# A change to a kernel

A Trainium2 kernel in raw Bass. Each change is traced through the code before it is run; then its result is given, and at the end why.

## The inputs

From the reference program:

~~~python
kernel_name = 'mk_early_fusion_d1_tok_img256_r4_c775e1'
~~~

The reference program's inputs, by name, type and shape:

~~~text
x: float32 [16, 1, 96, 96]
txt: float32 [16, 128, 64]
L0_tok_conv_w: float32 [4, 1, 2, 2]
L0_tok_conv_b: float32 [4]
L0_tok_wq: float32 [64, 64]
L0_tok_bq: float32 [64]
L0_tok_wk: float32 [64, 64]
L0_tok_bk: float32 [64]
L0_tok_wv: float32 [64, 64]
L0_tok_bv: float32 [64]
L0_tok_wo: float32 [64, 64]
L0_tok_bo: float32 [64]
L0_attn_base_phases: float32 [2048, 64]
L0_attn_Wk1: float32 [64, 64]
L0_attn_bk1: float32 [64]
L0_attn_Wk2: float32 [64, 32]
L0_attn_bk2: float32 [32]
L0_attn_Wq1: float32 [64, 64]
L0_attn_bq1: float32 [64]
L0_attn_Wq2: float32 [64, 32]
L0_attn_bq2: float32 [32]
L0_attn_Wvc: float32 [64, 64]
L0_attn_bvc: float32 [64]
L0_attn_Wvp: float32 [64, 64]
L0_attn_bvp: float32 [64]
L0_attn_Wg1: float32 [64, 16]
L0_attn_bg1: float32 [16]
L0_attn_Wg2: float32 [16, 2]
L0_attn_bg2: float32 [2]
L0_attn_ln_g: float32 [64]
L0_attn_ln_b: float32 [64]
L0_attn_Wo: float32 [64, 64]
L0_attn_bo: float32 [64]
L0_ffn_Wg: float32 [64, 8]
L0_ffn_bg: float32 [8]
L0_ffn_W1: float32 [8, 64, 256]
L0_ffn_b1: float32 [8, 256]
L0_ffn_W2: float32 [8, 256, 64]
L0_ffn_b2: float32 [8, 64]
~~~

## The kernel

This version passes the check below. Parts that the changes do not touch are left out, as marked.

~~~python
from contextlib import ExitStack
import numpy as np
import concourse.bass as bass
from concourse import mybir
F32 = mybir.dt.float32
F32R = mybir.dt.float32r
ACT = mybir.ActivationFunctionType
ALU = mybir.AluOpType
AX = mybir.AxisListType
B, IMG, D, TXT = 16, 96, 64, 128
CH = 4
PATCH = (IMG // 2) ** 2 // D
SI = CH * PATCH
SC = SI // 2
L = SI + TXT
NP = B // 2
COLS = NP * L
NWIN = COLS // 128
GW = [min(4, NWIN - g) for g in range(0, NWIN, 4)]
NG = len(GW)
E, HID = 8, 256
MCH = [(m, min(128, L - m)) for m in range(0, L, 128)]
MOFF = [0, L, 2 * L - 128]
MEND = MOFF[2] + L - 256
EPS = 1e-5
LAST_PAIR = [min(512 * g + 128 * GW[g] - 1, COLS - 1) // L for g in range(NG)]
LAST_GROUP = [(L * b + L - 1) // 512 for b in range(NP)]
TWO_PI_1 = 6.28125
TWO_PI_2 = float(np.float32(np.round((2 * np.pi - TWO_PI_1) * 2 ** 22) / 2 ** 22))
TWO_PI_3 = float(np.float32(2 * np.pi - TWO_PI_1 - TWO_PI_2))
ROUND = 1.5 * 2.0 ** 23
PI32 = 3.1415925
COL = {}
for _name, _n in [("conv_w", 16), ("conv_b", 4), ("bq", 1), ("bk", 1), ("bv", 1), ("bo", 1),
                  ("kq1", 1), ("k2", 1), ("q2", 1), ("vp", 1), ("ln_g", 1), ("ln_b", 1), ("b1", 16),
                  ("sign", 1), ("sin_scale", 1), ("sin_bias", 1), ("half_pi", 1)]:
    COL[_name] = (sum(n for _, n in COL.values()), _n)
NCOL = sum(n for _, n in COL.values())
ROW = {}
for _name, _n in [("bvc", 64), ("bo", 64), ("bg1", 16), ("wg2", 32), ("bg2", 2), ("bg", 8), ("rank", 8)]:
    ROW[_name] = (sum(n for _, n in ROW.values()), _n)
NROW = sum(n for _, n in ROW.values())
SPL = {}
for _name, _n in [("kq1", 128), ("vc", 64), ("vp", 256), ("g1", 16), ("gate", 8)]:
    SPL[_name] = (sum(n for _, n in SPL.values()), _n)
NSPL = sum(n for _, n in SPL.values())
def make_plan():
    slots = {}
    def put(slot, order, stage, i):
        slots.setdefault(slot, []).append((order, stage, i))
    for b in range(NP):
# ... lines 52 to 56 left out
    for g in range(NG):
        s = LAST_PAIR[g] + 5
        put(s, 5, "h0_t", g)
        put(s, 6, "ln1_stats", g)
        put(s + 1, 5.5, "ln1_norm", g)
        put(s + 2, 6, "xn_t", g)
        put(s + 3, 7, "mix_gate", g)
    s3 = NP + 4
    for b in range(NP):
        put(s3 + b, 8, "hidden", b)
        put(s3 + b, 9, "values", b)
        put(s3 + b + 1, 7.5, "phases", b)
    s4 = s3 + NP + 1
    for b in range(NP):
        put(s4 - 1, 20 + b, "trig", b)
        put(s4 + b, 8, "memory", b)
        put(s4 + b + 1, 9, "recall", b)
    s5 = s4 + NP + 2
    for g in range(NG):
        for e in range(E):
            put(s5 + E * g + e, 10, "expert", E * g + e)
            put(s5 + E * g + e + 1, 10.5, "expert_out", E * g + e)
        put(s5 + E * g + E + 1, 10.7, "finish", g)
    for g in range(NG):
        s = [s4 + 3, s4 + 6, s5 + 4, s5 + 12, s5 + 20][g]
        d = 1 if g < 2 else 1
        put(s, 11, "combine", g)
        put(s, 12, "ln2_stats", g)
# ... lines 85 to 93 left out
PLAN = make_plan()
def fusion_block(nc, x_a, x_b, cols_d, tokw_d, phase_d, rows_d, attw_d, spl_d, txt_d, const_d, w1_d,
                 w2_d, b2_d, sel_d, out):
    with ExitStack() as ctx:
        def sb(name, shape, dt=F32):
            return ctx.enter_context(nc.sbuf_tensor(name, shape, dt))
        def sem(name):
            return ctx.enter_context(nc.semaphore(name))
        cols = sb("cols", [128, NCOL])
        rows = sb("rows", [128, NROW])
        tokw = sb("tokw", [128, 512])
        attw = sb("attw", [128, 192])
        ident = sb("ident", [128, 128])
        mask = sb("mask", [128, MEND])
        spl_raw = sb("spl_raw", [128, NSPL])
        spl_h = sb("spl_h", [128, NSPL], F32R)
        spl_l = sb("spl_l", [128, NSPL], F32R)
        w1_h = sb("w1_h", [128, E * HID], F32R)
        w1_l = sb("w1_l", [128, E * HID], F32R)
        w2 = sb("w2", [128, 16, 64])
        b2_raw = sb("b2_raw", [32, 128])
# ... lines 115 to 118 left out
        minus_half = sb("minus_half", [128, 8])
# ... lines 120 to 124 left out
        cos_n = sb("cos_n", [128, L])
        sin_n = sb("sin_n", [128, L])
        arena = sb("arena", [128, 4, 1024])
        flat = arena[:, :, :].rearrange("p a b -> p (a b)")
        hidden_e = arena
        pix = flat[:, 0:1152].rearrange("p (v t b s) -> p v t (b s)", v=2, t=4, b=4)
        feat = flat[:, 1152:2304].rearrange("p (b c s) -> p b c s", b=NP, c=CH)
        featf = flat[:, 1152:2304].rearrange("p (b s) -> p b s", b=NP)
        w1_raw = sb("w1_raw", [128, E * HID])
        early = sb("early", [128, 2 * NP * SI])
        qs = early[:, 0:NP * SI].rearrange("p (b s) -> p b s", b=NP)
        ks = early[:, NP * SI:].rearrange("p (b s) -> p b s", b=NP)
        y = early[:, 0:4 * L].rearrange("p (n k t) -> p n k t", n=2, k=2)
        cum = early[:, 4 * L:8 * L].rearrange("p (n k t) -> p n k t", n=2, k=2)
        vs = sb("vs", [128, 4, 256])
        early_p = sb("early_p", [128, 16 * SI])
        probs = early_p[:, 0:8 * SI].rearrange("p (n k s) -> p n k s", n=2, k=4)
        probs_t = early_p[:, 8 * SI:].rearrange("p (n h s) -> p n h s", n=2, h=2)
        mem = early_p[:, 0:4 * MEND].rearrange("p (n h s) -> p n h s", n=2, h=2)
        negmax = sb("negmax", [128, 2, 4])
        rsum = sb("rsum", [128, 2, 4])
        rinv = sb("rinv", [128, 2, 4])
        mixed = sb("mixed", [128, 2, SI])
        h0s = sb("h0s", [128, NP, L])
        h0f = h0s[:, :, :].rearrange("p b l -> p (b l)")
        res = sb("res", [128, NWIN * 128])
# ... lines 151 to 161 left out
        hid = sb("hid", [128, 2, 2, L])
        trig = sb("trig", [128, 2, COLS])
        vc = sb("vc", [128, NP, 384])
        ones = sb("ones", [128, L])
# ... lines 166 to 177 left out
        lg = sb("lg", [128, 8, 8])
        eq = sb("eq", [128, 8, 8])
        k1 = sb("k1", [128, 8, 8])
        k2 = sb("k2", [128, 8, 8])
        top = sb("top", [128, 4, 8])
        dl = sb("dl", [128, NG, 8])
        tl = sb("tl", [128, NG, 8])
        wsp = sb("wsp", [128, 4, 2, 16])
        wt = sb("wt", [32, 2, 512], F32R)
        scaled = sb("scaled", [128, 2, 512])
        acc = w1_raw[:, 0:1024].rearrange("p (n c) -> p n c", n=2)
        wide = w1_raw[:, 1024:2048].rearrange("p (n c) -> p n c", n=2)
        sel_raw = comb[0:32, :, :].rearrange("p n c -> p (n c)").rearrange("p (e c) -> p e c", e=E)
        ps = ctx.enter_context(nc.psum_tensor("ps", [128, 8, 512], F32))
        ld = {n: sem("ld_" + n) for n in ("pixa", "pixb", "cols", "tokw", "phase", "rows", "attw", "spl",
                                          "txt", "ident", "mask", "w1", "w2", "b2", "sel")}
        S = {n: sem(n) for n in (
            "conv", "qk_mm", "v_mm", "qk_sb", "v_sb", "score_mm", "rowmax", "exps", "rowinv", "pnorm",
            "pt_mm", "pt_v", "pt_a", "mix_mm", "mix_sb", "tok_mm", "h0_sb",
            "ht_mm", "h0t", "xt_mm", "xhl_sb", "mg_mm", "mg_z", "mg_t", "mg_p", "res_bo", "res_1",
            "split", "w1split", "hid_mm", "hid_sb", "vp_mm", "vp_used", "vc_mm", "vc_sb", "ph_mm", "ph_sb",
            "ph_abs", "trig_sb", "cum_sb", "pos_sb", "reduced", "base_abs", "base_trig", "base_n", "consts",
            "mem_mm", "mem_sb", "rec_mm", "rec_sb", "comb_mm", "comb_sb", "ns_mm", "ns_sb",
            "ao_mm", "h1_sb", "lg_mm", "route_d", "route_t", "route_w", "wt_mm", "wt_sb", "rb_mm", "rb_sb",
            "e1_mm", "gelu", "e2_mm", "scaled_sb", "acc_sb", "stored", "small", "wide_mm", "wide_sb",
            "fin_mm", "out_sb", "vchain", "pchain", "lg_sb")}
        var_ok = [sem(f"var{k}") for k in range(3)]
        rstd_ok = [sem(f"rstd{k}") for k in range(3)]
        hl_ok = [sem(f"hl{k}") for k in range(3)]
        def col(name, i=0, lo=0, hi=128):
            c = COL[name][0] + i
            return cols[lo:hi, c:c + 1]
        def row(name):
            a, n = ROW[name]
            return rows[:, a:a + n]
        def split(part, name):
            a, n = SPL[name]
            return part[:, a:a + n]
        def blocks(ap, width=64):
            return ap.rearrange("p (k d) -> p k d", d=width)
        def spread(ap, n, width=64):
            return ap.unsqueeze(2).to_broadcast([128, n, width])
        def over(ap, n):
            return ap.unsqueeze(1).to_broadcast([128, n, ap.shape[-1]])
        def nb(g):
            return 2 * GW[g]
        def cut(g):
            return slice(512 * g, 512 * g + 128 * GW[g])
        def xt_steps(g):
            return [range(w, min(w + 2, GW[g])) for w in range(0, GW[g], 2)]
        XT_DONE = [sum(len(xt_steps(k)) for k in range(g + 1)) for g in range(NG)]
        NXT = XT_DONE[-1]
        BLK_BEFORE = [sum(nb(k) for k in range(g)) for g in range(NG)]
        block = ctx.enter_context(nc.Block())
        @block.sync
        def _(sp):
            sp.dma_start(pix[:, 0, :, :], x_a).then_inc(ld["pixa"], 16)
            sp.dma_start(tokw[:, :], tokw_d).then_inc(ld["tokw"], 16)
            sp.dma_start(pix[:, 1, :, :], x_b).then_inc(ld["pixb"], 16)
            sp.dma_start(h0s[:, :, SI:L], txt_d).then_inc(ld["txt"], 16)
            sp.dma_start(spl_raw[:, :], spl_d).then_inc(ld["spl"], 16)
            sp.dma_start(attw[:, :], attw_d).then_inc(ld["attw"], 16)
            sp.dma_start(mask[:, :], const_d[:, 128:]).then_inc(ld["mask"], 16)
            sp.dma_start(w1_raw[:, :], w1_d).then_inc(ld["w1"], 16)
# ... lines 242 to 244 left out
            for g in range(NG):
                sp.wait_ge(S["out_sb"], g + 1)
                for h in range(2):
                    dst = out[COLS * h + 512 * g:COLS * h + 512 * g + 128 * GW[g], :]
                    src = res[:, cut(g)].rearrange("p (w h d) -> p w h d", h=2, d=64)[:, :, h, :]
                    sp.dma_start(dst.rearrange("(w p) d -> p w d", p=128), src).then_inc(S["stored"], 16)
            sp.wait_ge(S["stored"], 16 * 2 * NG)
        @block.gpsimd
        def _(pool):
            steps = [0]
            def link(ins):
                steps[0] += 1
                ins.then_inc(S["pchain"], 1)
                pool.wait_ge(S["pchain"], steps[0])
            pool.memset(minus_half[:, :], -0.5)
            pool.memset(ones[:, :], 1.0).then_inc(S["consts"], 1)
            pool.wait_ge(ld["phase"], 16)
            raw = phase[:, 0, :]
            link(pool.tensor_scalar(turns[:, :], raw, float(1 / (2 * np.pi)), ROUND, ALU.mult, ALU.add))
            link(pool.tensor_scalar(turns[:, :], turns[:, :], ROUND, None, ALU.subtract))
            for part in (TWO_PI_1, TWO_PI_2, TWO_PI_3):
                link(pool.tensor_scalar(turn_part[:, :], turns[:, :], part, None, ALU.mult))
                link(pool.tensor_tensor(raw, raw, turn_part[:, :], ALU.subtract))
            pool.tensor_scalar(raw, raw, PI32, -PI32, ALU.min, ALU.max).then_inc(S["reduced"], 1)
            pool.wait_ge(S["base_trig"], 1)
            pool.tensor_tensor(cos_n[:, :], cos_p[:, :], phase[:, 1, :], ALU.mult)
# ... lines 271 to 276 left out
            def root(kind, g):
                pool.wait_ge(var_ok[kind], g + 1)
                pool.tensor_tensor(rstd[:, g % 2, 0:nb(g)], vare[:, g % 2, 0:nb(g)],
                                   minus_half[:, 0:nb(g)], ALU.pow).then_inc(rstd_ok[kind], 1)
            for stage, i in PLAN:
                if stage == "ln1_stats":
                    root(0, i)
                elif stage == "ln1_norm":
                    pool.wait_ge(hl_ok[0], i + 1)
                    pool.wait_ge(ld["rows"], 16)
                    pool.tensor_tensor(blocks(res[:, cut(i)]), blocks(res[:, cut(i)]),
                                       over(row("bo"), nb(i)), ALU.add).then_inc(S["res_bo"], 1)
                    pool.wait_ge(S["res_bo"], i + 1)
                    pool.tensor_tensor(res[:, cut(i)], res[:, cut(i)], xn[:, i % 2, 0:128 * GW[i]],
                                       ALU.add).then_inc(S["res_1"], 1)
                elif stage == "values":
                    pool.wait_ge(S["cum_sb"], i + 1)
                    link(pool.tensor_tensor(cum[:, i % 2, 0, :], cum[:, i % 2, 0, :], cos_n[:, :], ALU.mult))
                    link(pool.tensor_tensor(cum[:, i % 2, 1, :], cum[:, i % 2, 1, :], sin_n[:, :], ALU.mult))
                    pool.tensor_tensor(h0s[:, i, :], cum[:, i % 2, 0, :], cum[:, i % 2, 1, :],
                                       ALU.add).then_inc(S["pos_sb"], 1)
                elif stage == "ln2_stats":
                    root(1, i)
                elif stage == "ln3_stats":
                    root(2, i)
                elif stage == "expert_out":
                    g = i // E
                    pool.wait_ge(S["scaled_sb"], i + 1)
                    pool.wait_ge(S["rb_sb"], g + 1)
                    if i > 0:
                        pool.wait_ge(S["acc_sb"], i)
                    pool.tensor_tensor(acc[:, g % 2, 0:128 * GW[g]], acc[:, g % 2, 0:128 * GW[g]],
                                       scaled[:, i % 2, 0:128 * GW[g]], ALU.add).then_inc(S["acc_sb"], 1)
        @block.scalar
        def _(act):
# ... lines 312 to 322 left out
            for stage, i in PLAN:
                if stage == "qkv":
                    act.wait_ge(S["v_mm"], i + 1)
                    if i >= 4:
                        act.wait_ge(S["mix_mm"], i - 3)
                    act.activation(vs[0:SC, i % 4, :], ps[0:SC, 1, 0:256], ACT.Copy).then_inc(S["v_sb"], 1)
                elif stage == "scores":
                    act.wait_ge(S["rowmax"], i + 1)
# ... lines 331 to 364 left out
                elif stage == "hidden":
                    act.wait_ge(S["hid_mm"], i + 1)
                    if i >= 2:
                        act.wait_ge(S["ph_mm"], i - 1)
                    act.activation(hid[:, i % 2, :, :], ps[:, 0:2, 0:L], ACT.Tanh, bias=col("kq1"))\
                        .then_inc(S["hid_sb"], 1)
                elif stage == "phases":
                    act.wait_ge(S["ph_mm"], i + 1)
                    act.activation(trig[:, 0, L * i:L * i + L], ps[:, 2, 0:L], ACT.Tanh, bias=col("k2"))
                    act.activation(trig[:, 1, L * i:L * i + L], ps[:, 3, 0:L], ACT.Tanh, bias=col("q2"))\
                        .then_inc(S["ph_sb"], 1)
                elif stage == "trig":
                    act.wait_ge(S["ph_abs"], i + 1)
                    act.activation(trig[:, :, L * i:L * i + L], trig[:, :, L * i:L * i + L], ACT.Sin,
                                   scale=col("sin_scale"), bias=col("sin_bias")).then_inc(S["trig_sb"], 1)
                elif stage == "recall":
                    act.wait_ge(S["rec_mm"], i + 1)
                    act.activation(cons[:, L * i:L * i + L], ps[:, 4 + i % 2, 0:L], ACT.Copy)\
                        .then_inc(S["rec_sb"], 1)
                elif stage == "norm_s":
                    act.wait_ge(S["ns_mm"], i + 1)
                    if i >= 2:
                        act.wait_ge(S["ao_mm"], i - 1)
                    act.activation(ns[:, i % 2, 0:128 * GW[i]], ps[:, 6, 0:128 * GW[i]], ACT.Identity,
                                   scale=col("ln_g"), bias=col("ln_b")).then_inc(S["ns_sb"], 1)
                elif stage == "route":
                    act.wait_ge(S["route_d"], i + 1)
                    act.activation(tl[:, i, 0:nb(i)], dl[:, i, 0:nb(i)], ACT.Tanh, scale=0.5)\
                        .then_inc(S["route_t"], 1)
                elif stage == "route_bias":
                    act.wait_ge(S["wt_mm"], i + 1)
                    if i >= 2:
                        act.wait_ge(S["wide_mm"], E * (i - 1))
                    act.activation(wt[:, i % 2, 0:128 * GW[i]], ps[0:32, 6, 0:128 * GW[i]], ACT.Copy)\
                        .then_inc(S["wt_sb"], 1)
                elif stage == "expert":
                    g = i // E
                    n = 128 * GW[g]
                    for j in range(2):
                        k = 2 * i + j
                        act.wait_ge(S["e1_mm"], k + 1)
                        if i >= 2:
                            act.wait_ge(S["e2_mm"], i - 1)
                        act.activation(hidden_e[:, k % 4, 0:2 * n].rearrange("p (h t) -> p h t", h=2),
                                       ps[:, 2 * j:2 * j + 2, 0:n], ACT.Gelu, bias=col("b1", 2 * (i % E) + j))\
                            .then_inc(S["gelu"], 1)
                    act.wait_ge(S["wide_mm"], i + 1)
                    if i >= 2:
                        act.wait_ge(S["scaled_sb"], i - 1)
                    act.activation(wide[:, i % 2, 0:n], ps[:, 4 + i % 2, 0:n], ACT.Copy).then_inc(S["wide_sb"], 1)
        @block.vector
        def _(dve):
            steps = [0]
            def link(ins):
                steps[0] += 1
                ins.then_inc(S["vchain"], 1)
                dve.wait_ge(S["vchain"], steps[0])
            dve.wait_ge(ld["cols"], 16)
            for v in range(2):
                dve.wait_ge(ld["pixa" if v == 0 else "pixb"], 16)
                for tap in range(4):
                    for c in range(CH):
# ... lines 427 to 449 left out
            def small_weights():
                dve.wait_ge(ld["b2"], 16)
                dve.wait_ge(ld["sel"], 16)
                link(dve.tensor_copy(b2_h[:, :], b2_raw[:, :]))
                dve.tensor_tensor(b2_l[:, :], b2_raw[:, :], b2_h[:, :].bitcast(F32), ALU.subtract)
                dve.tensor_copy(sel[:, :, :], sel_raw).then_inc(S["small"], 1)
            def moments(kind, g, src):
                n = nb(g)
# ... lines 458 to 470 left out
            def normalise(kind, g, src, dst):
                dve.wait_ge(rstd_ok[kind], g + 1)
                for k in range(nb(g)):
                    ins = dve.tensor_scalar(dst[:, 64 * k:64 * k + 64], src[:, 64 * k:64 * k + 64],
                                            mean[:, g % 2, k:k + 1], rstd[:, g % 2, k:k + 1],
                                            ALU.subtract, ALU.mult)
                return ins
            def split_tokens(kind, g):
                n = nb(g)
                x = blocks(xn[:, g % 2, 0:64 * n])
                link(dve.tensor_copy(hl[:, g % 2, 0:n, 0, :].bitcast(F32R), x))
                dve.tensor_tensor(hl[:, g % 2, 0:n, 1, :], x, hl[:, g % 2, 0:n, 0, :], ALU.subtract)\
                    .then_inc(hl_ok[kind], 1)
            def pick(n, values, one_hot, best):
                link(dve.tensor_reduce(best, values, AX.X, ALU.max))
                link(dve.tensor_tensor(eq[:, 0:n, :], values, spread(best, n, 8), ALU.is_equal))
                link(dve.tensor_tensor(eq[:, 0:n, :], eq[:, 0:n, :], over(row("rank"), n), ALU.mult))
                link(dve.tensor_reduce(top[:, 3, 0:n], eq[:, 0:n, :], AX.X, ALU.max))
                link(dve.tensor_tensor(one_hot, eq[:, 0:n, :], spread(top[:, 3, 0:n], n, 8), ALU.is_equal))
            for stage, i in PLAN:
                if stage == "qkv":
                    dve.wait_ge(S["qk_mm"], i + 1)
                    dve.tensor_scalar(qs[:, i, :], ps[:, 0, 0:SI], col("bq"), float(D) ** -0.5, ALU.add, ALU.mult)
                    dve.tensor_scalar(ks[:, i, :], ps[:, 0, SI:2 * SI], col("bk"), None, ALU.add)\
                        .then_inc(S["qk_sb"], 1)
                elif stage == "scores":
                    dve.wait_ge(S["score_mm"], i + 1)
                    b0 = 2 + 2 * (i % 2)
                    dve.tensor_reduce(negmax[0:SC, i % 2, :].rearrange("p (h c) -> p h c", h=2),
                                      ps[0:SC, b0:b0 + 2, 0:2 * SI].rearrange("p h (c t) -> p h c t", c=2),
                                      AX.X, ALU.max, negate=True).then_inc(S["rowmax"], 1)
                elif stage == "probs_t":
                    dve.wait_ge(S["exps"], i + 1)
                    dve.reciprocal(rinv[0:SC, i % 2, :], rsum[0:SC, i % 2, :]).then_inc(S["rowinv"], 1)
                    dve.wait_ge(S["rowinv"], i + 1)
                    dve.tensor_tensor(probs[0:SC, i % 2, :, :], probs[0:SC, i % 2, :, :],
                                      rinv[0:SC, i % 2, :].unsqueeze(2).to_broadcast([SC, 4, SI]), ALU.mult)\
                        .then_inc(S["pnorm"], 1)
# ... lines 509 to 536 left out
                elif stage == "values":
                    dve.wait_ge(S["vp_mm"], i + 1)
                    if i == 0:
                        dve.wait_ge(S["base_trig"], 1)
                        dve.wait_ge(S["consts"], 1)
                    if i >= 2:
                        dve.wait_ge(S["pos_sb"], i - 1)
# ... lines 544 to 565 left out
                elif stage == "memory":
                    dve.wait_ge(S["mem_mm"], i + 1)
                    if i == 0:
                        dve.wait_ge(ld["mask"], 16)
# ... lines 570 to 643 left out
                elif stage == "expert_out":
                    g = i // E
                    n = nb(g)
                    dve.wait_ge(S["e2_mm"], i + 1)
                    dve.wait_ge(S["wide_sb"], i + 1)
                    if i >= 2:
                        dve.wait_ge(S["acc_sb"], i - 1)
                    dve.tensor_tensor(scaled[:, i % 2, 0:64 * n], ps[:, 4 + i % 2, 0:64 * n],
                                      wide[:, i % 2, 0:64 * n], ALU.mult).then_inc(S["scaled_sb"], 1)
                elif stage == "finish":
                    n = 64 * nb(i)
# ... lines 655 to 657 left out
        def _(pe):
            def exact(outp, lhs_parts, rhs_parts, start=True, stop=True):
                pe.matmul(outp, lhs_parts[0], rhs_parts[0], start=start, stop=False)
                return pe.matmul(outp, lhs_parts[1], rhs_parts[1], start=False, stop=stop)
            reader = {}
            def take(bank, read_out, count):
                if bank in reader:
                    pe.wait_ge(*reader[bank])
                reader[bank] = (S[read_out], count)
            wq, wk, wo, wv = (tokw[:, 128 * k:128 * k + 128] for k in range(4))
            for stage, i in PLAN:
                if stage == "qkv":
                    if i == 0:
                        pe.wait_ge(ld["tokw"], 16)
                    pe.wait_ge(S["conv"], 16 if i < 4 else 32)
                    if i >= 1:
                        pe.wait_ge(S["qk_sb"], i)
                    if i >= 5:
                        pe.wait_ge(S["h0_sb"], i - 4)
                    pe.matmul(ps[:, 0, 0:SI], wq, featf[:, i, :], start=True, stop=True)
                    pe.matmul(ps[:, 0, SI:2 * SI], wk, featf[:, i, :], start=True, stop=True).then_inc(S["qk_mm"], 1)
                    if i >= 1:
                        pe.wait_ge(S["v_sb"], i)
                    if i >= 4:
                        pe.wait_ge(S["mix_sb"], i - 3)
                    for c in range(2):
                        ins = pe.matmul(ps[0:SC, 1, 128 * c:128 * c + 128], featf[:, i, SC * c:SC * c + SC], wv,
                                        start=True, stop=True)
                    ins.then_inc(S["v_mm"], 1)
                elif stage == "scores":
                    pe.wait_ge(S["qk_sb"], i + 1)
                    if i >= 2:
                        pe.wait_ge(S["pt_v"], i - 1)
                        pe.wait_ge(S["pt_a"], i - 1)
                    for h in range(2):
                        for c in range(2):
                            ins = pe.matmul(ps[0:SC, 2 + 2 * (i % 2) + h, SI * c:SI * c + SI],
                                            qs[64 * h:64 * h + 64, i, SC * c:SC * c + SC],
                                            ks[64 * h:64 * h + 64, i, :], start=True, stop=True)
                    ins.then_inc(S["score_mm"], 1)
                elif stage == "probs_t":
                    pe.wait_ge(S["pnorm"], i + 1)
                    if i == 0:
                        pe.wait_ge(ld["ident"], 16)
                    for h in range(2):
                        for c in range(2):
                            for t in range(2):
                                ins = pe.transpose(ps[0:SC, 2 + 2 * (i % 2) + h, SI * t + SC * c:SI * t + SC * c + SC],
                                                   probs[0:SC, i % 2, 2 * h + c, SC * t:SC * t + SC],
                                                   ident[0:SC, 0:SC])
                    ins.then_inc(S["pt_mm"], 1)
                elif stage == "mix":
                    pe.wait_ge(S["pt_v"], i + 1)
                    pe.wait_ge(S["pt_a"], i + 1)
                    pe.wait_ge(S["v_sb"], min(i + 4, NP))
                    if i >= 1:
                        pe.wait_ge(S["mix_sb"], i)
# ... lines 715 to 720 left out
                elif stage == "tok_out":
                    pe.wait_ge(S["mix_sb"], i + 1)
                    pe.wait_ge(S["qk_sb"], min(i + 5, NP))
                    if i >= 1:
                        pe.wait_ge(S["h0_sb"], i)
                    pe.matmul(ps[:, 0, 0:SI], wo, mixed[:, i % 2, :], start=True, stop=True).then_inc(S["tok_mm"], 1)
                elif stage == "h0_t":
                    pe.wait_ge(S["h0_sb"], LAST_PAIR[i] + 1)
# ... lines 729 to 735 left out
                elif stage in ("xn_t", "xn2_t"):
                    second = stage == "xn2_t"
                    pe.wait_ge(hl_ok[2 if second else 0], i + 1)
                    for s, ws in enumerate(xt_steps(i)):
                        n = (NXT if second else 0) + XT_DONE[i] - len(xt_steps(i)) + s
# ... lines 741 to 758 left out
                elif stage == "hidden":
                    pe.wait_ge(S["xhl_sb"], XT_DONE[LAST_GROUP[i]])
                    if i == 0:
                        pe.wait_ge(S["split"], 1)
                        pe.wait_ge(S["h0_sb"], NP)
                        pe.wait_ge(S["mix_sb"], NP)
                    else:
                        pe.wait_ge(S["hid_sb"], i)
# ... lines 767 to 771 left out
                elif stage == "values":
                    if i == 0:
                        pe.wait_ge(S["pt_v"], NP)
                        pe.wait_ge(S["pt_a"], NP)
                    else:
                        pe.wait_ge(S["vp_used"], i)
# ... lines 778 to 783 left out
                    for k, (m, size) in enumerate(MCH):
                        for h in range(2):
                            x = xhl[:, h, L * i + m:L * i + m + size]
                            o = 128 * k + 64 * h
                            ins = exact(ps[0:size, 5, o:o + 64], (x, x), (split(spl_h, "vc"), split(spl_l, "vc")))
                    ins.then_inc(S["vc_mm"], 1)
                elif stage == "phases":
                    pe.wait_ge(S["hid_sb"], i + 1)
                    if i == 0:
                        pe.wait_ge(ld["attw"], 16)
                    else:
                        pe.wait_ge(S["ph_sb"], i)
                    for r in range(2):
                        for h in range(2):
                            ins = pe.matmul(ps[64 * h:64 * h + 64, 2 + r, 0:L], attw[64 * r:64 * r + 64, 0:64],
                                            hid[64 * r:64 * r + 64, i % 2, h, :], start=True, stop=True)
                    ins.then_inc(S["ph_mm"], 1)
                elif stage == "memory":
                    pe.wait_ge(S["trig_sb"], i + 1)
                    if i == 0:
                        pe.wait_ge(S["hid_sb"], NP)
                        pe.wait_ge(S["ph_sb"], NP)
                    if i >= 2:
                        pe.wait_ge(S["mem_sb"], i - 1)
                    for h in range(2):
                        for k, (m, size) in enumerate(MCH):
                            c = L * i + m
                            ins = pe.matmul(ps[0:size, 2 * (i % 2) + h, MOFF[k]:MOFF[k] + L - m],
                                            trig[64 * h:64 * h + 64, 0, c:c + size],
                                            trig[64 * h:64 * h + 64, 1, c:L * i + L], start=True, stop=True)
                    ins.then_inc(S["mem_mm"], 1)
                elif stage == "recall":
                    pe.wait_ge(S["mem_sb"], i + 1)
                    if i == 0:
                        pe.wait_ge(S["vc_sb"], NP)
                        pe.wait_ge(S["vp_used"], NP)
                    if i >= 2:
                        pe.wait_ge(S["rec_sb"], i - 1)
                    for h in range(2):
                        for k, (m, size) in enumerate(MCH):
                            o = 128 * k + 64 * h
                            ins = pe.matmul(ps[64 * h:64 * h + 64, 4 + i % 2, m:L], vc[0:size, i, o:o + 64],
# ... lines 826 to 841 left out
                    for w in range(GW[i]):
                        ins = pe.transpose(ps[:, 6, 128 * w:128 * w + 128], comb[:, i % 2, 128 * w:128 * w + 128],
                                           ident[:, :])
                    ins.then_inc(S["ns_mm"], 1)
                elif stage == "attn_out":
                    pe.wait_ge(S["ns_sb"], i + 1)
                    take(7, "h1_sb", i + 1)
                    for w in range(GW[i]):
                        ins = pe.matmul(ps[:, 7, 128 * w:128 * w + 128], ns[:, i % 2, 128 * w:128 * w + 128],
                                        attw[:, 64:192], start=True, stop=True)
                    ins.then_inc(S["ao_mm"], 1)
                elif stage == "route":
                    pe.wait_ge(S["xhl_sb"], NXT + XT_DONE[i])
                    take(6, "lg_sb", i + 1)
                    for k in range(nb(i)):
                        c = 512 * i + 128 * (k // 2)
                        ins = pe.matmul(ps[:, 6, 16 * k:16 * k + 16], xhl[:, k % 2, c:c + 128],
                                        gate_hl[:, :, 16:24], start=True, stop=True)
                    ins.then_inc(S["lg_mm"], 1)
                elif stage == "route_bias":
# ... lines 862 to 869 left out
                    if i == 0:
                        pe.wait_ge(S["small"], 1)
                    x = wt[:, i % 2, 0:128 * GW[i]]
                    exact(ps[:, 7, 0:128 * GW[i]], (b2_h[:, :], b2_l[:, :]), (x, x)).then_inc(S["rb_mm"], 1)
                elif stage == "finish":
                    pe.wait_ge(S["acc_sb"], E * (i + 1))
                    take(7, "out_sb", i + 1)
                    for w in range(GW[i]):
# ... lines 878 to 880 left out
                elif stage == "expert":
                    g = i // E
                    n = 128 * GW[g]
                    if i == 0:
                        pe.wait_ge(S["w1split"], 1)
                        pe.wait_ge(S["mem_sb"], NP)
                    pe.wait_ge(S["xhl_sb"], NXT + XT_DONE[g])
                    for j in range(2):
                        k = 2 * i + j
                        if k >= 2:
                            pe.wait_ge(S["gelu"], k - 1)
                        c = 128 * (2 * (i % E) + j)
                        wts = (w1_h[:, c:c + 128], w1_l[:, c:c + 128])
                        for h in range(2):
                            x = xhl[:, h, 512 * g:512 * g + n]
                            ins = exact(ps[:, 2 * j + h, 0:n], wts, (x, x))
                        ins.then_inc(S["e1_mm"], 1)
                    pe.wait_ge(S["wt_sb"], g + 1)
                    if i >= 2:
                        pe.wait_ge(S["scaled_sb"], i - 1)
                    elif i == 0:
                        pe.wait_ge(S["rec_sb"], NP)
                    pe.matmul(ps[:, 4 + i % 2, 0:n], sel[:, i % E, :], wt[:, g % 2, 0:n], start=True, stop=True)\
                        .then_inc(S["wide_mm"], 1)
                elif stage == "expert_out":
                    g = i // E
                    n = 128 * GW[g]
                    pe.wait_ge(S["gelu"], 2 * i + 2)
                    pe.wait_ge(S["wide_sb"], i + 1)
                    if i == 0:
                        pe.wait_ge(ld["w2"], 16)
                    for j in range(2):
                        for h in range(2):
                            ins = pe.matmul(ps[64 * h:64 * h + 64, 4 + i % 2, 0:n], w2[:, 2 * (i % E) + j, :],
                                            hidden_e[:, (2 * i + j) % 4, n * h:n * h + n],
                                            start=(j == 0), stop=(j == 1))
                    ins.then_inc(S["e2_mm"], 1)
def _stack(a):
    return np.concatenate([a, a], axis=0)
def _diagonal(a):
    out = np.zeros((128, 128), np.float32)
    out[0:64, 0:64] = a
    out[64:128, 64:128] = a
    return out
def kernel(**inputs):
# ... lines 926 to 929 left out
    att = {k[8:]: v for k, v in a.items() if k.startswith("L0_attn_")}
# ... lines 931 to 935 left out
    col = {
        "conv_w": np.broadcast_to(tok["conv_w"].reshape(1, 16), (128, 16)),
        "conv_b": np.broadcast_to(tok["conv_b"].reshape(1, 4), (128, 4)),
        "bq": _stack(tok["bq"]), "bk": _stack(tok["bk"]), "bv": _stack(tok["bv"]), "bo": _stack(tok["bo"]),
        "kq1": np.concatenate([att["bk1"], att["bq1"]]),
        "k2": np.concatenate([att["bk2"]] * 4), "q2": np.concatenate([att["bq2"]] * 4),
# ... lines 942 to 948 left out
    zero = np.zeros((64, 64), np.float32)
# ... lines 950 to 953 left out
    for o, (m, size) in zip(MOFF, MCH):
# ... lines 955 to 959 left out
    for h in range(2):
        b2[:, h, :, h, :] = ffn["b2"]
        for e in range(E):
            sel[:, h, e, e, h, :] = 1
    phases = _stack(att["base_phases"][0:L].T)
    arrays = {
        "x_a": px[:, 0], "x_b": px[:, 1],
        "cols": np.concatenate([np.asarray(col[k], np.float32).reshape(128, n) for k, (_, n) in COL.items()], 1),
        "tokw": np.concatenate([_diagonal(tok[k].T) for k in ("wq", "wk", "wo", "wv")], 1),
        "phase": np.stack([phases, np.broadcast_to((1 / np.sqrt(pos)).astype(np.float32), (128, L))], 1),
        "rows": np.broadcast_to(np.concatenate([np.asarray(row[k], np.float32).reshape(-1) for k in ROW]),
                                (128, NROW)),
        "attw": np.concatenate([np.concatenate([np.concatenate([att[k]] * 2, 1) for k in ("Wk2", "Wq2")], 0),
                                _diagonal(att["Wo"])], 1),
        "spl": np.concatenate([_stack(spl[k]) for k in SPL], 1),
        "txt": txt,
        "const": np.concatenate([np.eye(128, dtype=np.float32), mask], 1),
        "w1": _stack(ffn["W1"].transpose(1, 0, 2).reshape(64, E * HID)),
        "w2": ffn["W2"].reshape(16, 128, 64).transpose(1, 0, 2),
        "b2": b2.reshape(32, 128), "sel": sel.reshape(32, E, 128),
    }
    arrays = {f"in_{k}": np.ascontiguousarray(v, dtype=np.float32) for k, v in arrays.items()}
    nc = _bacc.Bacc("TRN2", target_bir_lowering=False, num_devices=1)
    args = [nc.dram_tensor(k, v.shape, F32, kind="ExternalInput").ap() for k, v in arrays.items()]
    out = nc.dram_tensor("out_0", (B * L, D), F32, kind="ExternalOutput").ap()
# ... lines 985 to 988 left out
~~~

## The check

Each version is built for the chip and then run in the instruction-level simulator with its race detector on. The run must end, and the outputs must be finite and agree with the reference within bounds. A version can fail by a data race, a semaphore race, a deadlock, NaN or inf, wrong values, a read of memory that it has not written, or a refusal by the build. The simulator fills memory that was never written with NaN and refuses most reads of bytes that still belong to an earlier tile.

## Change 1, to the kernel above

~~~diff
--- before.py
+++ after.py
@@ -23,6 +23,7 @@
 MOFF = [0, L, 2 * L - 128]
 MEND = MOFF[2] + L - 256
 EPS = 1e-5
+WARM_UP = 10
 LAST_PAIR = [min(512 * g + 128 * GW[g] - 1, COLS - 1) // L for g in range(NG)]
 LAST_GROUP = [(L * b + L - 1) // 512 for b in range(NP)]
 TWO_PI_1 = 6.28125
@@ -68,7 +69,7 @@
         put(s3 + b + 1, 7.5, "phases", b)
     s4 = s3 + NP + 1
     for b in range(NP):
-        put(s4 - 1, 20 + b, "trig", b)
+        put(s4 - 1 if b < 2 else s4 + b - 2, 20 + b, "trig", b)
         put(s4 + b, 8, "memory", b)
         put(s4 + b + 1, 9, "recall", b)
     s5 = s4 + NP + 2
@@ -102,7 +103,7 @@
         cols = sb("cols", [128, NCOL])
         rows = sb("rows", [128, NROW])
         tokw = sb("tokw", [128, 512])
-        attw = sb("attw", [128, 192])
+        attw = sb("attw", [128, 256])
         ident = sb("ident", [128, 128])
         mask = sb("mask", [128, MEND])
         spl_raw = sb("spl_raw", [128, NSPL])
@@ -131,11 +132,12 @@
         feat = flat[:, 1152:2304].rearrange("p (b c s) -> p b c s", b=NP, c=CH)
         featf = flat[:, 1152:2304].rearrange("p (b s) -> p b s", b=NP)
         w1_raw = sb("w1_raw", [128, E * HID])
-        early = sb("early", [128, 2 * NP * SI])
+        early = sb("early", [128, 3 * NP * SI])
         qs = early[:, 0:NP * SI].rearrange("p (b s) -> p b s", b=NP)
-        ks = early[:, NP * SI:].rearrange("p (b s) -> p b s", b=NP)
+        ks = early[:, NP * SI:].rearrange("p (h b s) -> p h b s", h=2, b=NP)
         y = early[:, 0:4 * L].rearrange("p (n k t) -> p n k t", n=2, k=2)
         cum = early[:, 4 * L:8 * L].rearrange("p (n k t) -> p n k t", n=2, k=2)
+        keyz = early[:, 8 * L:12 * L].rearrange("p (n h t) -> p n h t", n=2, h=2)
         vs = sb("vs", [128, 4, 256])
         early_p = sb("early_p", [128, 16 * SI])
         probs = early_p[:, 0:8 * SI].rearrange("p (n k s) -> p n k s", n=2, k=4)
@@ -184,7 +186,7 @@
         tl = sb("tl", [128, NG, 8])
         wsp = sb("wsp", [128, 4, 2, 16])
         wt = sb("wt", [32, 2, 512], F32R)
-        scaled = sb("scaled", [128, 2, 512])
+        scaled = vs[:, :, :].rearrange("p (n a) c -> p n (a c)", n=2)
         acc = w1_raw[:, 0:1024].rearrange("p (n c) -> p n c", n=2)
         wide = w1_raw[:, 1024:2048].rearrange("p (n c) -> p n c", n=2)
         sel_raw = comb[0:32, :, :].rearrange("p n c -> p (n c)").rearrange("p (e c) -> p e c", e=E)
@@ -199,7 +201,7 @@
             "ph_abs", "trig_sb", "cum_sb", "pos_sb", "reduced", "base_abs", "base_trig", "base_n", "consts",
             "mem_mm", "mem_sb", "rec_mm", "rec_sb", "comb_mm", "comb_sb", "ns_mm", "ns_sb",
             "ao_mm", "h1_sb", "lg_mm", "route_d", "route_t", "route_w", "wt_mm", "wt_sb", "rb_mm", "rb_sb",
-            "e1_mm", "gelu", "e2_mm", "scaled_sb", "acc_sb", "stored", "small", "wide_mm", "wide_sb",
+            "e1_mm", "gelu", "e2_mm", "scaled_sb", "acc_sb", "stored", "small", "zeros", "wide_mm", "wide_sb",
             "fin_mm", "out_sb", "vchain", "pchain", "lg_sb")}
         var_ok = [sem(f"var{k}") for k in range(3)]
         rstd_ok = [sem(f"rstd{k}") for k in range(3)]
@@ -256,8 +258,11 @@
                 steps[0] += 1
                 ins.then_inc(S["pchain"], 1)
                 pool.wait_ge(S["pchain"], steps[0])
-            pool.memset(minus_half[:, :], -0.5)
             pool.memset(ones[:, :], 1.0).then_inc(S["consts"], 1)
+            link(pool.memset(minus_half[:, :], -0.5))
+            link(pool.memset(ks[64:128, 0, :, :], 0.0))
+            pool.memset(ks[0:64, 1, :, :], 0.0).then_inc(S["zeros"], 1)
+            pool.wait_ge(S["zeros"], 1)
             pool.wait_ge(ld["phase"], 16)
             raw = phase[:, 0, :]
             link(pool.tensor_scalar(turns[:, :], raw, float(1 / (2 * np.pi)), ROUND, ALU.mult, ALU.add))
@@ -290,6 +295,9 @@
                     pool.tensor_tensor(res[:, cut(i)], res[:, cut(i)], xn[:, i % 2, 0:128 * GW[i]],
                                        ALU.add).then_inc(S["res_1"], 1)
                 elif stage == "values":
+                    if i == 0:
+                        pool.wait_ge(S["score_mm"], NP)
+                        pool.memset(keyz[:, :, :, :], 0.0).then_inc(S["zeros"], 1)
                     pool.wait_ge(S["cum_sb"], i + 1)
                     link(pool.tensor_tensor(cum[:, i % 2, 0, :], cum[:, i % 2, 0, :], cos_n[:, :], ALU.mult))
                     link(pool.tensor_tensor(cum[:, i % 2, 1, :], cum[:, i % 2, 1, :], sin_n[:, :], ALU.mult))
@@ -375,8 +383,19 @@
                         .then_inc(S["ph_sb"], 1)
                 elif stage == "trig":
                     act.wait_ge(S["ph_abs"], i + 1)
-                    act.activation(trig[:, :, L * i:L * i + L], trig[:, :, L * i:L * i + L], ACT.Sin,
-                                   scale=col("sin_scale"), bias=col("sin_bias")).then_inc(S["trig_sb"], 1)
+                    if i == 0:
+                        act.wait_ge(S["zeros"], 2)
+                    else:
+                        if i >= 2:
+                            act.wait_ge(S["mem_mm"], i - 1)
+                    act.activation(trig[:, 1, L * i:L * i + L], trig[:, 1, L * i:L * i + L], ACT.Sin,
+                                   scale=col("sin_scale"), bias=col("sin_bias"))
+                    for h in range(2):
+                        r = slice(64 * h, 64 * h + 64)
+                        ins = act.activation(keyz[r, i % 2, h, :], trig[r, 0, L * i:L * i + L], ACT.Sin,
+                                             scale=col("sin_scale", 0, 64 * h, 64 * h + 64),
+                                             bias=col("sin_bias", 0, 64 * h, 64 * h + 64))
+                    ins.then_inc(S["trig_sb"], 1)
                 elif stage == "recall":
                     act.wait_ge(S["rec_mm"], i + 1)
                     act.activation(cons[:, L * i:L * i + L], ps[:, 4 + i % 2, 0:L], ACT.Copy)\
@@ -491,8 +510,11 @@
                 if stage == "qkv":
                     dve.wait_ge(S["qk_mm"], i + 1)
                     dve.tensor_scalar(qs[:, i, :], ps[:, 0, 0:SI], col("bq"), float(D) ** -0.5, ALU.add, ALU.mult)
-                    dve.tensor_scalar(ks[:, i, :], ps[:, 0, SI:2 * SI], col("bk"), None, ALU.add)\
-                        .then_inc(S["qk_sb"], 1)
+                    for h in range(2):
+                        r = slice(64 * h, 64 * h + 64)
+                        ins = dve.tensor_scalar(ks[r, h, i, :], ps[r, 0, SI:2 * SI],
+                                                col("bk", 0, 64 * h, 64 * h + 64), None, ALU.add)
+                    ins.then_inc(S["qk_sb"], 1)
                 elif stage == "scores":
                     dve.wait_ge(S["score_mm"], i + 1)
                     b0 = 2 + 2 * (i % 2)
@@ -665,6 +687,9 @@
                     pe.wait_ge(*reader[bank])
                 reader[bank] = (S[read_out], count)
             wq, wk, wo, wv = (tokw[:, 128 * k:128 * k + 128] for k in range(4))
+            pe.wait_ge(S["consts"], 1)
+            for _ in range(WARM_UP):
+                pe.matmul(ps[:, 7, 0:L], ones[:, 0:128], ones[:, :], start=True, stop=True)
             for stage, i in PLAN:
                 if stage == "qkv":
                     if i == 0:
@@ -686,14 +711,15 @@
                     ins.then_inc(S["v_mm"], 1)
                 elif stage == "scores":
                     pe.wait_ge(S["qk_sb"], i + 1)
+                    if i == 0:
+                        pe.wait_ge(S["zeros"], 1)
                     if i >= 2:
                         pe.wait_ge(S["pt_v"], i - 1)
                         pe.wait_ge(S["pt_a"], i - 1)
                     for h in range(2):
                         for c in range(2):
                             ins = pe.matmul(ps[0:SC, 2 + 2 * (i % 2) + h, SI * c:SI * c + SI],
-                                            qs[64 * h:64 * h + 64, i, SC * c:SC * c + SC],
-                                            ks[64 * h:64 * h + 64, i, :], start=True, stop=True)
+                                            qs[:, i, SC * c:SC * c + SC], ks[:, h, i, :], start=True, stop=True)
                     ins.then_inc(S["score_mm"], 1)
                 elif stage == "probs_t":
                     pe.wait_ge(S["pnorm"], i + 1)
@@ -795,8 +821,8 @@
                         pe.wait_ge(S["ph_sb"], i)
                     for r in range(2):
                         for h in range(2):
-                            ins = pe.matmul(ps[64 * h:64 * h + 64, 2 + r, 0:L], attw[64 * r:64 * r + 64, 0:64],
-                                            hid[64 * r:64 * r + 64, i % 2, h, :], start=True, stop=True)
+                            ins = pe.matmul(ps[64 * h:64 * h + 64, 2 + r, 0:L], attw[:, 64 * r:64 * r + 64],
+                                            hid[:, i % 2, h, :], start=True, stop=True)
                     ins.then_inc(S["ph_mm"], 1)
                 elif stage == "memory":
                     pe.wait_ge(S["trig_sb"], i + 1)
@@ -807,10 +833,9 @@
                         pe.wait_ge(S["mem_sb"], i - 1)
                     for h in range(2):
                         for k, (m, size) in enumerate(MCH):
-                            c = L * i + m
                             ins = pe.matmul(ps[0:size, 2 * (i % 2) + h, MOFF[k]:MOFF[k] + L - m],
-                                            trig[64 * h:64 * h + 64, 0, c:c + size],
-                                            trig[64 * h:64 * h + 64, 1, c:L * i + L], start=True, stop=True)
+                                            keyz[:, i % 2, h, m:m + size], trig[:, 1, L * i + m:L * i + L],
+                                            start=True, stop=True)
                     ins.then_inc(S["mem_mm"], 1)
                 elif stage == "recall":
                     pe.wait_ge(S["mem_sb"], i + 1)
@@ -848,7 +873,7 @@
                     take(7, "h1_sb", i + 1)
                     for w in range(GW[i]):
                         ins = pe.matmul(ps[:, 7, 128 * w:128 * w + 128], ns[:, i % 2, 128 * w:128 * w + 128],
-                                        attw[:, 64:192], start=True, stop=True)
+                                        attw[:, 128:256], start=True, stop=True)
                     ins.then_inc(S["ao_mm"], 1)
                 elif stage == "route":
                     pe.wait_ge(S["xhl_sb"], NXT + XT_DONE[i])
@@ -969,8 +994,10 @@
         "phase": np.stack([phases, np.broadcast_to((1 / np.sqrt(pos)).astype(np.float32), (128, L))], 1),
         "rows": np.broadcast_to(np.concatenate([np.asarray(row[k], np.float32).reshape(-1) for k in ROW]),
                                 (128, NROW)),
-        "attw": np.concatenate([np.concatenate([np.concatenate([att[k]] * 2, 1) for k in ("Wk2", "Wq2")], 0),
-                                _diagonal(att["Wo"])], 1),
+        "attw": np.concatenate([np.concatenate([att["Wk2"], att["Wk2"], zero], 1),
+                                np.concatenate([zero, att["Wq2"], att["Wq2"]], 1),
+                                _diagonal(att["Wo"])[0:64], _diagonal(att["Wo"])[64:128]], 0)
+        .reshape(2, 2, 64, 128).transpose(1, 2, 0, 3).reshape(128, 256),
         "spl": np.concatenate([_stack(spl[k]) for k in SPL], 1),
         "txt": txt,
         "const": np.concatenate([np.eye(128, dtype=np.float32), mask], 1),
~~~

### Trace

1. The hunks in order.
- Constant `WARM_UP = 10`.
- `make_plan` moves "trig" b>=2 from slot `s4 - 1` to `s4 + b - 2`.
- `attw` grows from 192 to 256 columns.
- `early` grows from 2304 to 3456 columns. `ks` gains an h axis, and `keyz` is a new view at 8L:12L.
- `scaled` becomes a view of `vs`.
- Semaphore `zeros` is new.
- Pool: `ones` first, then linked memsets of `minus_half` and `ks`; a `keyz` memset at "values" 0.
- ACT "trig" is split in three, with new waits.
- DVE "qkv" writes the `ks` halves.
- PE: ten warm-up matmuls in bank 7; full-K scores, phases and memory; `attw[:, 128:256]`.
- Host: new `attw` layout.

2. Constants. SI=144, SC=72, L=272, NP=8, COLS=2176, NWIN=17, GW=[4,4,4,4,1]. MCH=(0,128),(128,128),(256,16); MOFF=[0,272,416], MEND=432. `early` has 3456 columns: `qs` 0:1152, `ks` 1152:3456 (2·8·144=2304, fits the rearrange). `y` is 0:1088, `cum` 1088:2176, `keyz` 2176:3264, which is 1088 = 2·2·272. All are in bounds. Space: early +4608 B, attw +256 B, scaled −4096 B, net +768 B per partition. The full total cannot be formed from the printed lines, and the growth is small.

3. Are the zero halves of `ks` written before they are read? Pool clears `ks[64:128, 0]` and `ks[0:64, 1]`, the first linked, the second with `zeros`=1. DVE writes `ks[0:64, 0, i]` and `ks[64:128, 1, i]`, disjoint from those. PE scores 0 waits `qk_sb`>=1 and `zeros`>=1. The pool link before the last memset makes `zeros`>=1 cover both memsets. DVE operands for h=1 all start at partition 64: output, `ps[64:128, 0, 144:288]` and the column of `bk`. There is one PSUM tensor input, which is legal. The increment sits on the last of three FIFO DVE writes.

4. Score arithmetic. For h=0, the stationary `qs[:, i, 72c:72c+72]` is 128x72 and the moving `ks[:, 0, i, :]` is 128x144, with rows 64:128 zero. Only head half 0 contributes. `qs` is finite on all partitions, so zero times finite stays zero. Same value as before.

5. `keyz` overlaps `ks`. Does the memset race with score reads or DVE key writes? Pool at "values" 0 does `pool.wait_ge(S["score_mm"], NP)`. Count 8 follows all score matmuls, which themselves followed `qk_sb` 8, so both kinds of access are ordered. Could that wait block? The next pool wait, `cum_sb`>=1, already needs `vp_mm`, for which PE "values" 0 waits `pt_v`>=8, after all scores. No new cycle. `cum` and `y` end at 2176, so pool and DVE work in "values" does not touch `keyz`. DVE's writes there are partly left out, but `cum` is bounded by its view.

6. Semaphore `zeros`: increments are 1 at start and 2 at "values" 0. Pool waits for 1 itself. PE's wait for 1 stands in scores 0, and the second increment needs `score_mm` 8, so it cannot stand in for the first. ACT's wait for 2 needs both. No ambiguity.

7. ACT "trig". i=0 waits `ph_abs`>=1 and `zeros`>=2, then writes sin over `trig[:, 1, 0:272]`, `keyz[0:64, 0, 0]` and `keyz[64:128, 0, 1]`. i=1 uses slot 1 and already sits behind the `zeros` wait. i=2 reuses slot 0 and waits `mem_mm`>=1, the count that memory 0 gives, which was the last reader of slot 0. i=7 waits `mem_mm`>=6, given by memory 5, reader of slot 1. Exact. The zero halves stay untouched in both slots. Scale and bias columns are cut to the same partitions as the input. The increment is on the last ACT instruction and the engine is strict FIFO.

8. Does the moved plan deadlock? s3=12, s4=21. "phases" 7 is in slot 20 order 7.5; trig 0 and 1 in slot 20 order 20 and 21. Trig 2 is in slot 21 order 22, after memory 0 (slot 21, order 8). Memory 0 needs `trig_sb` 1, `hid_sb` 8, `ph_sb` 8, all earlier. Trig 7 is in slot 26, memory 5 in slot 26 order 8, memory 7 in slot 28. Memory i needs `trig_sb` i+1, from slot s4+i-2, earlier, and `mem_sb` i-1 from DVE memory i-2. ACT recall i-2 comes in slot s4+i-1, after trig i, and PE memory i-2 does not need it. Each printed dependency points backward in plan order, including if the DVE's `ph_abs` (left out) sits in either "phases" or "trig". s5=31 is beyond all of it.

9. Memory matmuls. h=0,k=1: stationary `keyz[:, i%2, 0, 128:256]` is 128x128, moving `trig[:, 1, L*i+128:L*i+272]` is 144 wide, output columns 272:416. k=2: 16 columns to 416:432. Bank limit 512 holds. The key rows of the other half are zero, the queries there are finite sines. `trig[:, 0]` is no longer replaced by its sine. Its printed readers are only the ACT activations. The left-out lines are not judged.

10. `attw`. A=[Wk2,Wk2,zero] is 64x(32+32+64)=64x128, B=[zero,Wq2,Wq2] likewise, C and D the rows of the Wo diagonal. Concatenation gives 256x128; reshape (2,2,64,128) and transpose (1,2,0,3) give partition = b·64+row, column = a·128+col. So rows 0:64 are A|C and rows 64:128 are B|D. `attw[:, 0:64]` is Wk2 pair over zero, `attw[:, 64:128]` zero over Wq2 pair, `attw[:, 128:256]` the full diagonal. `hid` rows 0:64 are keys and 64:128 queries by `kq1`. r=0 and r=1 give the old products. `zero` is defined at the printed line before.

11. `scaled` over `vs`. `vs` [128,4,256] merges to [128,2,512] contiguously. Last readers of `vs` are PE mix matmuls. The first DVE write waits `e2_mm`>=1, issued later on PE, where the Trainium skill's tensor engine page says matmuls complete in program order. The ACT writes into `vs` precede those reads through `v_sb`. The pool and DVE handshake by `acc_sb` i-1 and `scaled_sb` is unchanged.

12. Warm-up. `ones` is written in full before `consts`=1, and PE waits it. Output `ps[:, 7, 0:272]` fits one bank. `start=True` each time, nothing accumulates. Any reader of bank 7 is released by a later PE increment. The first `take(7, ...)` has no wait, but only PE has touched the bank by then on printed lines. Later `start=True` clears the written bits.

13. Moving `minus_half` after `consts`: who relies on it? Only pool's `root`, and `link` waits for that memset. The DVE's `consts` wait covers `ones`, which carries the increment.

14. Weighing. No printed line shows an unordered access, an unfillable wait or a wrong product. The riskiest new access is ACT's rewriting of `keyz` slot i%2 against memory i-2, closed by `act.wait_ge(S["mem_mm"], i - 1)`, with the initial clear closed by `act.wait_ge(S["zeros"], 2)`. The remaining doubt lies in left-out lines and the SBUF total. The forecast is that this version passes.

Verdict before the run: it passes the check (chance of passing: 88 in 100).

### Result

The version passed the check.

## Why change 1 passed

A near version failed with a data race:

~~~text
RaceCondition: Serialization hazard (Pool instruction with Q7 core 4 writing SBUF partitions 64-79 then Pool instruction with Q7 core 0 writing SBUF partitions 64-79): the earlier instruction is Pool instruction #33 and engine Pool is only synchronized with Pool instructions through #30 when the current instruction issues; two Q7 cores both reading, or both writing, the same 16 SBUF partitions at the same time can corrupt data and hang the Pool engine (seen on trn2 hardware). Make the Pool engine wait for the earlier instruction's completion before it issues the current one.
Earlier instruction:
[cut]
~~~

From that version to this one:

~~~diff
--- before.py
+++ after.py
@@ -298,7 +298,5 @@
                     if i == 0:
                         pool.wait_ge(S["score_mm"], NP)
-                        link(pool.memset(keyz[64:128, :, 0, :], 0.0))
-                        pool.memset(keyz[0:64, :, 1, :], 0.0).then_inc(S["zeros"], 1)
-                        pool.wait_ge(S["zeros"], 2)
+                        pool.memset(keyz[:, :, :, :], 0.0).then_inc(S["zeros"], 1)
                     pool.wait_ge(S["cum_sb"], i + 1)
                     link(pool.tensor_tensor(cum[:, i % 2, 0, :], cum[:, i % 2, 0, :], cos_n[:, :], ALU.mult))
~~~

The easiest place to break was the clear of `keyz` in the Pool "values" stage. In a Pool compute instruction the Q7 cores are counted from the operand's start partition. The message states the rule: two cores must not both write the same 16 partitions unless Pool has waited for the earlier instruction. The Trainium skill's GPSIMD page adds that consecutive Pool instructions are no barrier between cores.

The near version cleared `keyz[64:128, :, 0, :]` first, so core 0 wrote partitions 64-79. The earlier instruction #33 had core 4 on 64-79, as an operand starting at partition 0 does. Pool was synchronized only through #30. The `link` around that memset waits after it, and `score_mm` is raised by PE, whose printed scores wait for Pool only through `zeros`>=1, so neither orders the Pool work just before the clear. The message's listing is cut; #33 is likely the second `res` addition (the one that raises `res_1`) or a `root` result, since neither is followed directly by a Pool wait on its own completion.

`pool.memset(keyz[:, :, :, :], 0.0)` starts at partition 0, so each core keeps its own 16 partitions. It also clears the halves that ACT fills later, after `act.wait_ge(S["zeros"], 2)`.

The start-64 clear that remains, `ks[64:128, 0, :, :]`, follows `link(pool.memset(minus_half[:, :], -0.5))` and is itself linked. The run reported nothing there.

On a chip. No chip run of this version is shown, and a pass in the simulator leaves that open.

The trace in hindsight. The forecast was right. Steps 3, 5 and 7 decided it: they close the order of the `ks` and `keyz` clears against PE, DVE and ACT. None, however, asked which Q7 core serves which partitions, though `ks[64:128, 0, :, :]` starts at 64 beside full-height Pool work; step 13 cites the protecting `link` only for `root`. The result settles, for the simulator, the doubts left in step 14: the unprinted lines and the SBUF total. Steps 8, 9 and 12 rested partly on left-out lines.

To carry over. When a change adds a Pool instruction whose operand starts at a partition other than 0, check that a wait or an explicit drain covers Pool's earlier instructions on the same partitions before Pool issues it, and again before the next one with a different start; a link placed after it does only the second, and a wait on another engine's semaphore does it only if that engine has waited for those Pool instructions, itself or through other engines.
